# A change to a kernel

A Trainium2 kernel in raw Bass. Each change is traced through the code before it is run; then its result is given, and at the end why.

## The inputs

From the reference program:

~~~python
kernel_name = 'mk_perceiver_d4_seqx_r4_8d9d63'
~~~

The reference program's inputs, by name, type and shape:

~~~text
x: float32 [16, 64, 256]
ctx_1024: float32 [16, 1601, 256]
mask_Bx1x1xS2_fk0: float32 [16, 1, 1, 1601]
mask_BxS2_ik0: int32 [16, 1601]
L0_xattn_Wq: float32 [256, 256]
L0_xattn_bq: float32 [256]
L0_xattn_Wk: float32 [256, 256]
L0_xattn_bk: float32 [256]
L0_xattn_Wv: float32 [256, 256]
L0_xattn_bv: float32 [256]
L0_xattn_Wo: float32 [256, 256]
L0_xattn_bo: float32 [256]
L0_attn_qkv_w: float32 [768, 256]
L0_attn_proj_w: float32 [256, 256]
L0_attn_proj_b: float32 [256]
L0_attn_slopes: float32 [16]
L0_ffn_gate_w: float32 [64, 256]
L0_ffn_gate_bias: float32 [64]
L0_ffn_Wg: float32 [64, 176, 256]
L0_ffn_Wu: float32 [64, 176, 256]
L0_ffn_Wd: float32 [64, 256, 176]
L0_ffn_Sg: float32 [352, 256]
L0_ffn_Su: float32 [352, 256]
L0_ffn_Sd: float32 [256, 352]
L1_xattn_Wq: float32 [256, 256]
L1_xattn_bq: float32 [256]
L1_xattn_Wk: float32 [256, 256]
L1_xattn_bk: float32 [256]
L1_xattn_Wv: float32 [256, 256]
L1_xattn_bv: float32 [256]
L1_xattn_Wo: float32 [256, 256]
L1_xattn_bo: float32 [256]
L1_attn_Wq: float32 [256, 1024]
L1_attn_Wk: float32 [256, 1024]
L1_attn_Wv: float32 [256, 1024]
L1_attn_Wo: float32 [1024, 256]
L1_ffn_fast_b: float32 [16, 16]
L1_ffn_w_fc: float32 [1024, 256]
L1_ffn_w_proj: float32 [256, 1024]
L1_ffn_u: float32 [1024, 16]
L1_ffn_v: float32 [16, 256]
L1_ffn_gate: float32 []
L2_xattn_Wq: float32 [256, 256]
L2_xattn_bq: float32 [256]
L2_xattn_Wk: float32 [256, 256]
L2_xattn_bk: float32 [256]
L2_xattn_Wv: float32 [256, 256]
L2_xattn_bv: float32 [256]
L2_xattn_Wh: float32 [256, 256]
L2_xattn_bh: float32 [256]
L2_attn_lower_bound: float32 [256]
L2_attn_W_in: float32 [256, 768]
L2_attn_b_in: float32 [768]
L2_attn_W_out: float32 [256, 256]
L2_attn_b_out: float32 [256]
L2_attn_gamma: float32 [256]
L2_attn_beta: float32 [256]
L2_ffn_router_w: float32 [256, 14]
L2_ffn_w1: float32 [14, 256, 512]
L2_ffn_b1: float32 [14, 512]
L2_ffn_w2: float32 [14, 512, 256]
L2_ffn_b2: float32 [14, 256]
L3_xattn_Wq: float32 [256, 256]
L3_xattn_bq: float32 [256]
L3_xattn_Wk: float32 [256, 256]
L3_xattn_bk: float32 [256]
L3_xattn_Wv: float32 [256, 256]
L3_xattn_bv: float32 [256]
L3_xattn_Wo: float32 [256, 256]
L3_xattn_bo: float32 [256]
L3_attn_Wq: float32 [256, 256]
L3_attn_bq: float32 [256]
L3_attn_Wk: float32 [256, 256]
L3_attn_bk: float32 [256]
L3_attn_Wv: float32 [256, 256]
L3_attn_bv: float32 [256]
L3_ffn_W1: float32 [1024, 256]
L3_ffn_b1: float32 [1024]
L3_ffn_W2: float32 [256, 1024]
L3_ffn_b2: float32 [256]
L3_ffn_scale: float32 []
~~~

## The kernel

This version passes the check below. Parts that the changes do not touch are left out, as marked.

~~~python
from collections import namedtuple
from contextlib import ExitStack, contextmanager
import numpy as np
import concourse.bass as bass
from concourse import mybir
F32 = mybir.dt.float32
I32 = mybir.dt.int32
F32R = mybir.dt.float32r
ALU = mybir.AluOpType
ACT = mybir.ActivationFunctionType
AX = mybir.AxisListType
P = 128
B, S, D = 16, 64, 256
TOK = B * S
# ... lines 15 to 25 left out
def stage(nc, names):
    sems = [nc.alloc_semaphore(f"{n}_{nc.next_id()}") for n in names.split()]
# ... lines 28 to 32 left out
def spread(ap, shape):
    return ap.to_broadcast(list(shape))
# ... lines 35 to 37 left out
        self.ctx = ctx
# ... lines 39 to 62 left out
    def sb(self, name, shape, dt=F32, ctx=None):
        return (ctx or self.ctx).enter_context(self.nc.sbuf_tensor(name, shape, dt))
# ... lines 65 to 142 left out
def refresh(net, tag, add=None, query=None, xn=None):
# ... lines 144 to 146 left out
    with ExitStack() as mem, stage(nc, names) as (
# ... lines 148 to 170 left out
        if query:
            @block.sync
            def _(sp):
# ... lines 174 to 178 left out
                if mask:
                    sp.wait_ge(m_high, 1)
                    sp.wait_ge(m_low, 1)
                    sp.dma_start(query.m_rows, m_parts[:].bitcast(F32)).then_inc(stored, 16)
                    sp.wait_ge(stored, 16)
# ... lines 184 to 222 left out
        def _(dve):
            for t in range(TILES + 1):
# ... lines 225 to 243 left out
                if mask and t == MASK_AT:
                    dve.wait_ge(mask_in, 16)
                    if mask == "mask_f32":
                        nc.vector.tensor_scalar(m[:], m[:], -1e9, None, ALU.mult).then_inc(m_full, 1)
                    else:
                        nc.vector.tensor_scalar(m[:], m[:].bitcast(I32), 0.0, -3e38, ALU.is_equal, ALU.mult).then_inc(m_full, 1)
# ... lines 250 to 261 left out
        def _(act):
# ... lines 263 to 270 left out
            for t in range(TILES + LEAD):
# ... lines 272 to 275 left out
                if mask and t == MASK_AT + LEAD:
                    act.wait_ge(m_full, 1)
# ... lines 278 to 284 left out
def cross_attention(net, tag, wk, bk, wv, bv, qT, m_rows, ahead):
# ... lines 286 to 289 left out
    GROUPS = [(0, 4), (4, 7), (7, 10), (10, 13)]
    KEYS = [(lo * P, min(hi * P, CTX)) for lo, hi in GROUPS]
    CYCLES = 8
    TOTAL = B * CYCLES
    EVEN = CTX + CTX % 2
    VALUE_TILES = [(0, 1), (1, 3), (3, 5), (5, 7), (7, 8), (8, 10), (10, 11), (11, 13)]
    FIRST = GROUPS[1][1]
    PARTS = [(0, FIRST), (FIRST, KEY_TILES)]
    names = ("wv_in bias_in raw_in0 raw_in1 wk_high wk_low wv_high wv_low high_done low_done pad_set mask_in0 mask_in1 side_set shift_set "
             "sums_set q_staged m_full max_done z_step z_ready z_turned nm_ready s_full exp_done k_full k_taken v_full "
             "v_taken pv_full o_taken o_step out_ready")
    with ExitStack() as mem, stage(nc, names) as (
            block, wv_in, bias_in, raw_in0, raw_in1, wk_high, wk_low, wv_high, wv_low, high_done, low_done, pad_set, mask_in0, mask_in1,
            side_set, shift_set, sums_set, q_staged, m_full, max_done, z_step, z_ready, z_turned, nm_ready, s_full,
            exp_done, k_full, k_taken, v_full, v_taken, pv_full, o_taken, o_step, out_ready):
        raw_in, mask_in = (raw_in0, raw_in1), (mask_in0, mask_in1)
        wh = net.sb(tag + "_wh", [P, 2, KC, D], F32R, ctx=mem)
        wl = net.sb(tag + "_wl", [P, 2, KC, D], F32R, ctx=mem)
        col = net.sb(tag + "_bk", [P, KC], ctx=mem)
        bvb = net.sb(tag + "_bv", [P, D], ctx=mem)
        raw = net.sb(tag + "_raw", [P, CTX], ctx=mem)
        ch = net.sb(tag + "_ch", [P, 2, KC, EVEN], F32R, ctx=mem)
        cl = net.sb(tag + "_cl", [P, 2, KC, EVEN], F32R, ctx=mem)
# ... lines 313 to 327 left out
        sets = [[net.bank(4 * n + j) for j in range(4)] for n in range(2)]
# ... lines 329 to 335 left out
        def probabilities(j, lo, hi):
            if hi <= FIRST:
                return first_p[:, j, lo:hi]
            return second_p[:, j, lo - FIRST:hi - FIRST]
        def place(k):
# ... lines 341 to 358 left out
        def _(sp):
            def load_context(b, k):
                sp.dma_start(staged(b, k), d["ctxT"][bass.ds(b, 1), k].rearrange("o p n -> p (o n)")).then_inc(raw_in[k], 16)
# ... lines 362 to 369 left out
            if masked:
                sp.wait_ge(side_set, 1)
# ... lines 372 to 378 left out
            for b in range(B - 2):
# ... lines 380 to 382 left out
                if masked:
                    sp.wait_ge(s_full, CYCLES * b + CYCLES)
                    load_masks(b + 2, b % 2)
        @block.gpsimd
        def _(pool):
            if masked:
                nc.gpsimd.memset(side[:].bitcast(F32), 1.0).then_inc(side_set, 1)
            for u in range(2):
                nc.gpsimd.memset(v[:, u].rearrange("p t (h w) -> p (t h) w", w=WINDOW)[:, :, 16:32], 1.0).then_inc(sums_set, 1)
# ... lines 392 to 398 left out
        def _(pe):
            def wait_copied(k):
                if keyed(k):
                    pe.wait_ge(k_taken, k + CYCLES + 1)
                else:
                    if scored(k):
                        pe.wait_ge(exp_done, 4 * k + 4)
                    if shifted(k):
                        pe.wait_ge(nm_ready, k // 4 + 2)
# ... lines 408 to 411 left out
            def wait_exp(k, banks):
                if scored(k):
                    pe.wait_ge(exp_done, 4 * k + banks)
            def scores(k):
                b, c, g = place(k)
                u, mine = b % 2, sets[k % 2]
                if g == 0:
                    pe.wait_ge(nm_ready, 2 * b + c + 1)
                lo, hi = GROUPS[g]
                shift = nm[:, c].unsqueeze(1)
                if masked:
                    for t in range(lo, hi):
                        for j in range(4):
                            r = slice(32 * j, 32 * j + 4)
                            nc.tensor.matmul(mine[j][:, (t - lo) * P:(t - lo + 1) * P], side[r, u, t * P:(t + 1) * P],
                                             nm[r, c], start=(t == lo), stop=True, skip_group_check=(t > lo))
                else:
                    for j in range(4):
                        r = slice(32 * j, 32 * j + 4)
                        nc.tensor.matmul(mine[j][:, 0:(hi - lo) * P].rearrange("p (t q) -> p t q", q=P), ones_r[r],
                                         spread(shift[r], (4, hi - lo, P)), start=True, stop=True)
                for t in range(lo, hi):
                    n = P if t < KEY_TILES - 1 else LAST_KEYS
                    for j in range(4):
                        r = slice(32 * j, 32 * j + 32)
                        last = nc.tensor.matmul(mine[j][0:n, (t - lo) * P:(t - lo + 1) * P], kT[r, c, t * P:t * P + n],
                                                qb[r, u, c], start=False, stop=True, skip_group_check=True)
                last.then_inc(s_full, 1)
            def maxima(k):
                b, c, g = place(k + 5)
                u, into = b % 2, sets[1 - k % 2]
                if c == 0 and g == 0:
                    pe.wait_ge(q_staged, 2 * b + 2)
                    if masked:
                        pe.wait_ge(mask_in[u], 32 * (b - u) + 64)
                    pe.wait_ge(k_taken, CYCLES * b + 1)
                lo, hi = KEYS[g]
                if masked:
                    even = hi + hi % 2
                    for j in range(4):
                        r = slice(32 * j, 32 * j + 2)
                        nc.tensor.matmul(into[j][:, 0:even - lo], ones_r[r], side[r, u, lo:even], start=True, stop=True)
                for j in range(4):
                    r = slice(32 * j, 32 * j + 32)
                    last = nc.tensor.matmul(into[j][:, 0:hi - lo], qb[r, u, c], kT[r, c, lo:hi], start=not masked, stop=True,
                                            skip_group_check=masked)
                last.then_inc(m_full, 1)
            def weigh(k):
                half, part = (k // 2 - 1) // 2, (k // 2 - 1) % 2
                u, c, bank = half // KC % 2, half % KC, sets[k % 2][0]
                lo, hi = PARTS[part]
                for e in range(2):
                    for t in range(lo, hi):
                        w = P if t < KEY_TILES - 1 else LAST_KEYS
                        for j in range(4):
                            at = (4 * c + j) * WINDOW + 16 * e
                            last = nc.tensor.matmul(bank[32 * j:32 * j + 32, e * S:(e + 1) * S], v[0:w, u, t, at:at + 32],
                                                    probabilities(j, t, t + 1)[0:w, 0, e * S:(e + 1) * S],
                                                    start=(t == lo), stop=(t == hi - 1))
                last.then_inc(pv_full, 1)
            def project_v(k):
                n = k + 4
                u, bank = n // CYCLES % 2, sets[k % 2][value_bank(k)]
                if n == 0:
                    pe.wait_ge(wv_low, 1)
                lo, hi = VALUE_TILES[n % CYCLES]
                for t in range(lo, hi):
                    w = P if t < KEY_TILES - 1 else LAST_KEYS
                    for c in range(KC):
                        for m, (x, y) in enumerate(((ch, wh), (cl, wh), (ch, wl))):
                            last = nc.tensor.matmul(bank[0:w, (t - lo) * D:(t - lo + 1) * D], x[:, u, c, t * P:t * P + w],
                                                    y[:, 1, c, :], start=(c == m == 0), stop=(c == KC - 1 and m == 2))
                last.then_inc(v_full, 1)
            def project_k(k):
                b, c, g = place(k + CYCLES)
                u, bank = b % 2, sets[k % 2][key_bank(k)]
                if c == 0 and g == 0:
                    pe.wait_ge(low_done, 2 * b + 2)
                lo, hi = KEYS[g]
                hi += hi % 2
# ... lines 492 to 495 left out
                last.then_inc(k_full, 1)
            def cycle(k):
                if compared(k - 1):
                    pe.wait_ge(max_done, k + 5)
# ... lines 500 to 506 left out
                if weighed(k):
                    wait_exp(k, 1)
                    if not scored(k):
                        pe.wait_ge(exp_done, 4 * TOTAL)
# ... lines 511 to 516 left out
                if shifted(k):
                    wait_exp(k, 4)
                    pe.wait_ge(z_ready, k // 4 + 2)
                    nc.tensor.transpose(sets[k % 2][3][:, 0:P], z[:].rearrange("p j r -> p (j r)").bitcast(F32),
                                        net.ident[:]).then_inc(z_turned, 1)
# ... lines 522 to 526 left out
            pe.wait_ge(shift_set, 2 + masked)
            pe.wait_ge(sums_set, 2)
# ... lines 529 to 531 left out
        def _(dve):
            def take_max(k):
                unit = k + 5
                b, c, g = place(unit)
                lo, hi = KEYS[g]
                dve.wait_ge(m_full, unit + 1)
                nc.vector.tensor_reduce(pm[:, c, :, g], net.quads[1 - k % 2][:, :, 0:hi - lo], AX.X, ALU.max).then_inc(max_done, 1)
# ... lines 539 to 541 left out
                dve.wait_ge(max_done, unit + 1)
                nc.vector.tensor_reduce(negmax[:], pm[:, c], AX.X, ALU.max, negate=True).then_inc(z_step, 1)
                dve.wait_ge(z_step, 2 * half + 1)
                nc.vector.tensor_copy(z[:, :, 2], negmax[:]).then_inc(z_step, 1)
                dve.wait_ge(z_step, 2 * half + 2)
                nc.vector.tensor_tensor(z[:, :, 3], negmax[:], z[:, :, 2], ALU.subtract).then_inc(z_ready, 1)
# ... lines 548 to 560 left out
            def take_v(k):
                n = k + 4
                u, bank = n // CYCLES % 2, sets[k % 2][value_bank(k)]
                lo, hi = VALUE_TILES[n % CYCLES]
                dve.wait_ge(v_full, n + 1)
                for t in range(lo, hi):
                    w = P if t < KEY_TILES - 1 else LAST_KEYS
                    heads = v[0:w, u, t].rearrange("p (h x f) -> p h x f", x=3, f=16)[:, :, 0:3:2]
                    ins = nc.vector.tensor_tensor(
                        heads, bank[0:w, (t - lo) * D:(t - lo + 1) * D].rearrange("p (h e f) -> p h e f", e=2, f=16),
                        bvb[0:w].rearrange("p (h e f) -> p h e f", e=2, f=16), ALU.add)
                ins.then_inc(v_taken, 1)
# ... lines 573 to 592 left out
            def take_q(b):
                for e in range(2):
                    nc.vector.tensor_scalar(qb[:, b % 2, :, e * S:(e + 1) * S], qT[:, :, b * S:(b + 1) * S],
                                            net.parity[:, 12 + e:13 + e], None, ALU.mult).then_inc(q_staged, 1)
            def cycle(k):
                b, c, g = place(k)
# ... lines 599 to 610 left out
            nc.vector.tensor_copy(ones_r[:], net.ones[:]).then_inc(shift_set, 1)
            nc.vector.memset(z[:].bitcast(F32), 0.0).then_inc(shift_set, 1)
            if masked:
                dve.wait_ge(shift_set, 2)
                nc.vector.memset(z[:, :, 0:2].bitcast(F32), 1.0).then_inc(shift_set, 1)
# ... lines 616 to 626 left out
            dve.wait_ge(bias_in, 32)
            for k in range(-CYCLES, TOTAL + 2):
                cycle(k)
            dve.wait_ge(out_ready, B)
        @block.scalar
        def _(act):
            def exponents(k):
                lo, hi = GROUPS[k % 4]
                act.wait_ge(s_full, k + 1)
                for j in range(4):
                    nc.scalar.activation(probabilities(j, lo, hi).rearrange("p t q -> p (t q)"),
                                         sets[k % 2][j][:, 0:(hi - lo) * P], ACT.Exp).then_inc(exp_done, 1)
            def split_high(b, k):
                act.wait_ge(raw_in[k], 16 * b + 16 * (1 - k))
                nc.scalar.activation(ch[:, b % 2, k, 0:CTX], staged(b, k), ACT.Copy).then_inc(high_done, 1)
            def take_shift(k):
                act.wait_ge(z_turned, k // 4 + 2)
                nc.scalar.activation(nm[:, (k // 4 + 1) % KC], sets[k % 2][3][:, 0:P], ACT.Copy).then_inc(nm_ready, 1)
            def take_keys(k):
                _, c, g = place(k)
                lo, hi = KEYS[g]
                act.wait_ge(k_full, k + CYCLES + 1)
                nc.scalar.activation(kT[:, c, lo:hi], sets[k % 2][key_bank(k)][:, 0:hi - lo], ACT.Identity,
                                     bias=col[:, c:c + 1]).then_inc(k_taken, 1)
            def cycle(k):
                b, c, g = place(k)
# ... lines 653 to 669 left out
def self_attention(net, tag, width, chunks, wts, extra_bias, ahead):
    with ExitStack() as mem:
        F = chunks * P
        qT = net.sb(tag + "_qT", [P, chunks, TOK], ctx=mem)
        kT = net.sb(tag + "_kT", [P, chunks, TOK], ctx=mem)
# ... lines 675 to 721 left out
def rotary_moved(net, tag, chunks, wts, outs):
# ... lines 723 to 728 left out
    with ExitStack() as mem, stage(nc, names) as (
# ... lines 730 to 737 left out
        def table(r):
# ... lines 739 to 794 left out
def attend_pairs(net, tag, width, chunks, wv, extra_bias, qT, kT, ahead):
# ... lines 796 to 801 left out
    with ExitStack() as mem, stage(nc, names) as (
# ... lines 803 to 822 left out
        def place(h):
# ... lines 824 to 837 left out
        def _(pe):
            def scores(n):
# ... lines 840 to 854 left out
                last.then_inc(s_full, 1)
            def values(b):
# ... lines 857 to 860 left out
                last.then_inc(v_full, 1)
# ... lines 862 to 906 left out
        def _(dve):
            def shift_scores(n):
                u = n % 2
                dve.wait_ge(s_full, n + 1)
# ... lines 911 to 949 left out
        def _(act):
            def exps(n):
                act.wait_ge(soft, n + 1)
                nc.scalar.activation(sc[:, n % 2], sc[:, n % 2], ACT.Exp).then_inc(p_ready, 1)
# ... lines 954 to 960 left out
            for b in range(B):
                act.wait_ge(v_full, b + 1)
# ... lines 963 to 974 left out
def causal_attention(net, tag):
# ... lines 976 to 978 left out
    with ExitStack() as mem, stage(nc, names) as (
# ... lines 980 to 1006 left out
        def _(pe):
# ... lines 1008 to 1020 left out
            def value(t):
# ... lines 1022 to 1026 left out
                last.then_inc(v_full, 1)
            def score(t):
# ... lines 1029 to 1034 left out
                last.then_inc(s_full, 1)
# ... lines 1036 to 1067 left out
        def _(dve):
            def take_value(t):
                dve.wait_ge(v_full, t + 1)
                nc.vector.tensor_tensor(v[:, t], values[t], bvb[:], ALU.add).then_inc(v_ready, 1)
            def mask_scores(t):
                dve.wait_ge(s_full, t + 1)
# ... lines 1074 to 1133 left out
def route_groups(net, tag, score, left):
    nc, d = net.nc, net.dram
    E, G, K = 64, 8, 8
    with ExitStack() as mem, stage(nc, "w_in logits sig chain rw_ready") as (
# ... lines 1138 to 1150 left out
        def _(sp):
            sp.dma_start(w[:], d["gate_wT"].rearrange("(c p) n -> p c n", p=P)).then_inc(w_in, 16)
            sp.dma_start(gb[:], spread(d["gate_bias"], (P, E))).then_inc(w_in, 16)
            sp.dma_start(tri[:], spread(d["tri8"].unsqueeze(0), (P, G, G))).then_inc(w_in, 16)
# ... lines 1155 to 1167 left out
        def _(dve):
            done = [0]
            def link(ins):
                done[0] += 1
                ins.then_inc(chain, 1)
                dve.wait_ge(chain, done[0])
# ... lines 1174 to 1176 left out
            for t in range(TILES):
                for g in range(G):
                    ins = nc.vector.max(top[:, t, g], choice[:, t, g * 8:(g + 1) * 8])
# ... lines 1180 to 1183 left out
            link(nc.vector.tensor_tensor(choice[:].rearrange("p t (g e) -> p (t g) e", g=G),
                                         choice[:].rearrange("p t (g e) -> p (t g) e", g=G),
                                         spread(gs[:].rearrange("p t g -> p (t g)").unsqueeze(2), (P, TILES * G, 8)),
                                         ALU.mult))
            for t in range(TILES):
                ins = nc.vector.max(best[:, t], choice[:, t])
            link(ins)
            for t in range(TILES):
                ins = nc.vector.match_replace(left[:, t], best[:, t], choice[:, t], -3e38)
            link(ins)
            link(nc.vector.tensor_scalar(left[:], left[:], -3e38, None, ALU.is_equal))
# ... lines 1195 to 1198 left out
            link(nc.vector.tensor_tensor(score[:], score[:], spread(tot[:].unsqueeze(2), (P, TILES, E)), ALU.mult))
            nc.vector.tensor_scalar(score[:], score[:], 2.5, None, ALU.mult).then_inc(rw_ready, 1)
            dve.wait_ge(rw_ready, 1)
def routed_experts(net, tag, xn, score, mask, x_rows, y_rows):
    nc, d = net.nc, net.dram
    E, K = 64, 8
    GU, HID = 352, 88
    WIDTH = KC * GU + 2 * D
    SLOTS = 7
    X_RING, Y_RING, BACK = 8, 8, 4
    PAIRED = TILES * K
    SHARED = 2 * TILES
    UNITS = SHARED + ROUTED_TILES
    names = ("const_in shared_in rows_out counted totals_ready chain owner_ready owner_turned tiles_known ones_made ones_used index_known "
             "gu_full silu_done h_ready turned xT_ready h_turned hT_ready down_done shared_added y_ready weighted added "
             + " ".join(f"w_in{s}" for s in range(SLOTS)) + " " + " ".join(f"x_in{s}" for s in range(X_RING)) + " "
             + " ".join(f"stored{s}" for s in range(Y_RING)) + " " + " ".join(f"back{r}" for r in range(BACK)))
    with ExitStack() as mem, stage(nc, names) as (
            block, const_in, shared_in, rows_out, counted, totals_ready, chain, owner_ready, owner_turned, tiles_known, ones_made,
            ones_used, index_known, gu_full, silu_done, h_ready, turned, xT_ready, h_turned, hT_ready, down_done, shared_added, y_ready,
            weighted, added, *sems):
        w_in, sems = sems[:SLOTS], sems[SLOTS:]
        x_in, sems = sems[:X_RING], sems[X_RING:]
        stored, back = sems[:Y_RING], sems[Y_RING:]
        before = net.sb(tag + "_before", [P, P], ctx=mem)
# ... lines 1224 to 1228 left out
        base = net.sb(tag + "_base", [P, E], ctx=mem)
        begun = net.sb(tag + "_begun", [P, E], ctx=mem)
        owner = net.sb(tag + "_owner", [P, 1], ctx=mem)
        owner_i = net.sb(tag + "_owneri", [1, P], I32, ctx=mem)
        spot = net.sb(tag + "_spot", [P, TILES, E], ctx=mem)
        slot = net.sb(tag + "_slot", [P, TILES, K], ctx=mem)
        slot_i = net.sb(tag + "_sloti", [P, 3, PAIRED], I32, ctx=mem)
        place = net.sb(tag + "_place", [P, 2, PAIRED], ctx=mem)
        pair = net.sb(tag + "_pair", [P, PAIRED + 2 * P], ctx=mem)
        of_tile = net.sb(tag + "_oftile", [P, 2, K, P], ctx=mem)
        of_row = net.sb(tag + "_ofrow", [P, 2, K, P], ctx=mem)
        to_pair = net.sb(tag + "_topair", [P, P], I32, ctx=mem)
        spare = net.sb(tag + "_spare", [P, P], ctx=mem)
        to_token = net.sb(tag + "_totoken", [P, P], I32, ctx=mem)
        eq = net.sb(tag + "_eq", [P, 2, K, E], ctx=mem)
        weight = net.sb(tag + "_weight", [P, TILES, K], ctx=mem)
        ws = net.sb(tag + "_ws", [P, 2, WIDTH], ctx=mem)
        w = net.sb(tag + "_w", [P, SLOTS, WIDTH], ctx=mem)
        xt = net.sb(tag + "_xt", [P, X_RING, D], ctx=mem)
        xT = net.sb(tag + "_xT", [P, 2, KC, P], ctx=mem)
        g = net.sb(tag + "_g", [P, 2, 2 * HID], ctx=mem)
# ... lines 1250 to 1252 left out
        yt = net.sb(tag + "_yt", [P, BACK, K, D], ctx=mem)
# ... lines 1254 to 1257 left out
        table = net.bank(0)[:, 0:P]
# ... lines 1259 to 1265 left out
        def _(sp):
            def load_weights(j):
                e = sp.value_load(owner_i[0:1, j:j + 1], min_val=0, max_val=E - 1)
                sp.dma_start(w[:, j % SLOTS], d["L0_pack"][bass.ds(e, 1)].rearrange("o p n -> p (o n)")).then_inc(w_in[j % SLOTS], 16)
            sp.dma_start(before[:], d["before"]).then_inc(const_in, 16)
            sp.dma_start(const[:], d["sort_rows"]).then_inc(const_in, 16)
            sp.dma_start(pair[:], d["pair_rows"]).then_inc(const_in, 16)
            sp.dma_start(ws[:], d["L0_shared"].rearrange("s p n -> p s n")).then_inc(shared_in, 16)
            sp.dma_start(x_rows.rearrange("(t p) n -> p t n", p=P), xn[:]).then_inc(rows_out, 16)
# ... lines 1275 to 1280 left out
            for s in range(Y_RING):
                sp.wait_ge(stored[s], 16 * uses(Y_RING, s))
            for t in range(TILES):
                if t >= BACK:
                    sp.wait_ge(added, K * (t - BACK + 2 - t % 2))
                rows = y_rows[t * P * K:(t + 1) * P * K, :].rearrange("(p k) n -> p (k n)", p=P)
                sp.dma_start(yt[:, t % BACK].rearrange("p k n -> p (k n)"), rows).then_inc(back[t % BACK], 16)
        @block.gpsimd
        def _(pool):
            def gather(j):
                s = j % X_RING
                if j >= X_RING:
                    pool.wait_ge(turned, j - X_RING + 1)
                pool.indirect_dma_start(xt[:, s], None, x_rows, bass.IndirectOffsetOnAxis(ap=to_token[:, j:j + 1], axis=0)).then_inc(x_in[s], 16)
            def scatter(j):
                s = j % Y_RING
                pool.wait_ge(y_ready, j + 1)
                pool.indirect_dma_start(y_rows, bass.IndirectOffsetOnAxis(ap=to_pair[:, j:j + 1], axis=0), y[:, s],
                                        None).then_inc(stored[s], 16)
            nc.gpsimd.memset(xt[:], 0.0).then_inc(rows_out, 1)
            pool.wait_ge(rows_out, 17)
            pool.wait_ge(index_known, 1)
            for j in range(X_RING):
                gather(j)
            for j in range(ROUTED_TILES):
                if j + X_RING < ROUTED_TILES:
                    gather(j + X_RING)
                scatter(j)
        @block.tensor
        def _(pe):
            def turn(n):
                j = n - SHARED
                pe.wait_ge(x_in[j % X_RING], 16 * (j // X_RING + 1))
                if j >= 2:
                    pe.wait_ge(xT_ready, j - 1)
                for c in range(KC):
                    last = nc.tensor.transpose(x_ps[j % 2][:, c * P:(c + 1) * P], xt[:, j % X_RING, c * P:(c + 1) * P], net.ident[:])
# ... lines 1318 to 1351 left out
            def index(t):
                pe.wait_ge(ones_made, 2 * t + 2)
                for k in range(K):
# ... lines 1355 to 1376 left out
        def _(dve):
            done = [0]
            def link(ins):
                done[0] += 1
                ins.then_inc(chain, 1)
                dve.wait_ge(chain, done[0])
# ... lines 1383 to 1389 left out
            link(nc.vector.tensor_tensor(steps[:], spread(pre[:, TILES].unsqueeze(2), (P, E, 8)),
                                         spread(edges.unsqueeze(1), (P, E, 8)), ALU.is_gt))
# ... lines 1392 to 1401 left out
            link(nc.vector.tensor_tensor(spot[:], spot[:], spread(base[:].unsqueeze(1), (P, TILES, E)), ALU.add))
            link(nc.vector.tensor_tensor(spot[:], spot[:], mask[:], ALU.mult))
            for t in range(TILES):
                ins = nc.vector.max(slot[:, t], spot[:, t])
            link(ins)
            link(nc.vector.tensor_scalar(slot_i[:, 0], slot[:].rearrange("p t k -> p (t k)"), -1.0, None, ALU.add))
            nc.vector.tensor_scalar(slot_i[:, 1], slot_i[:, 0], 7, None, ALU.logical_shift_right).then_inc(chain, 1)
            link_two = nc.vector.tensor_scalar(slot_i[:, 2], slot_i[:, 0], P - 1, None, ALU.bitwise_and)
            done[0] += 1
            link(link_two)
            link(nc.vector.tensor_copy(place[:], slot_i[:, 1:3]))
            dve.wait_ge(owner_turned, 1)
            nc.vector.tensor_scalar(owner_i[:], count[0:1, 0:P], -1.0, None, ALU.add).then_inc(tiles_known, 1)
            def ones(t):
                if t >= 2:
                    dve.wait_ge(ones_used, t - 1)
                for k in range(K):
                    n = t * K + k
                    ins = nc.vector.tensor_scalar(of_tile[:, t % 2, k], pair[:, PAIRED:PAIRED + P], place[:, 0, n:n + 1], pair[:, n:n + 1],
                                                  ALU.is_equal, ALU.mult)
                ins.then_inc(ones_made, 1)
                nc.vector.tensor_tensor(of_row[:, t % 2], spread(pair[:, PAIRED:PAIRED + P].unsqueeze(1), (P, K, P)),
                                        spread(place[:, 1, t * K:(t + 1) * K].unsqueeze(2), (P, K, P)), ALU.is_equal).then_inc(ones_made, 1)
            def index():
                dve.wait_ge(ones_used, TILES)
                link(nc.vector.scalar_tensor_tensor(spare[:], table, 0.0, pair[:, PAIRED + P:], ALU.is_equal, ALU.mult))
                link(nc.vector.scalar_tensor_tensor(to_pair[:], table, -1.0, spare[:], ALU.add, ALU.add))
                nc.vector.tensor_scalar(to_token[:], to_pair[:], 3, TOK - 1, ALU.logical_shift_right, ALU.bitwise_and).then_inc(index_known, 1)
            def take_rows(n):
                j = n - SHARED
                dve.wait_ge(turned, j + 1)
                if j >= 2:
                    dve.wait_ge(gu_full, n - 1)
                nc.vector.tensor_copy(xT[:, j % 2], x_ps[j % 2][:, 0:D].rearrange("p (c n) -> p c n", c=KC)).then_inc(xT_ready, 1)
            def multiply(n):
                dve.wait_ge(silu_done, n + 1)
# ... lines 1438 to 1440 left out
            def take_output(n):
# ... lines 1442 to 1447 left out
                if j >= Y_RING:
                    dve.wait_ge(stored[j % Y_RING], 16 * (j // Y_RING))
                nc.vector.tensor_copy(y[:, j % Y_RING], y_ps[o % 2][:, 0:D]).then_inc(y_ready, 1)
            def find_weights(t):
                u = t % 2
                link(nc.vector.tensor_tensor(eq[:, u], spread(spot[:, t].unsqueeze(1), (P, K, E)),
                                             spread(slot[:, t].unsqueeze(2), (P, K, E)), ALU.is_equal))
                link(nc.vector.tensor_tensor(eq[:, u], eq[:, u], spread(score[:, t].unsqueeze(1), (P, K, E)), ALU.mult))
# ... lines 1456 to 1471 left out
            for n in range(TILES * K):
                t, k = 2 * (n // (2 * K)) + n % 2, n // 2 % K
# ... lines 1474 to 1479 left out
            dve.wait_ge(added, TILES * K)
# ... lines 1481 to 1497 left out
def top1_experts(net, tag, xn, x_rows, y_rows):
    nc, d = net.nc, net.dram
    E, FC = 14, 4
    o_2, o_b1, o_b2 = KC * FC * P, KC * FC * P + FC * D, KC * FC * P + FC * D + FC
    SLOTS = 6
# ... lines 1503 to 1507 left out
    with ExitStack() as mem, stage(nc, names) as (
            block, router_in, const_in, zero_set, cleared, logits, chain, shifted, ex, weighted, counted, cum_full,
            tiles_known, slots_known, scattered, turned, xT_ready, h_full, h_ready, y_full, y_ready, stored, added, *sems):
        w_in, x_in, back = sems[:SLOTS], sems[SLOTS:-TILES], sems[-TILES:]
        rt = net.sb(tag + "_gw", [P, KC, E], ctx=mem)
        before = net.sb(tag + "_before", [P, P], ctx=mem)
# ... lines 1514 to 1537 left out
        xt = net.sb(tag + "_xt", [P, TOP1_TILES, D], ctx=mem)
# ... lines 1539 to 1547 left out
        def _(sp):
            sp.dma_start(rt[:], d["router_w"].rearrange("(c p) n -> p c n", p=P)).then_inc(router_in, 16)
            sp.dma_start(const[:], spread(d["sort_const"], (P, E + 8 + TOP1_TILES))).then_inc(const_in, 16)
            sp.dma_start(tri[:], spread(d["tri14"].unsqueeze(0), (P, E, E))).then_inc(const_in, 16)
            sp.dma_start(before[:], d["before"]).then_inc(const_in, 16)
            sp.wait_ge(zero_set, 1)
            sp.dma_start(x_rows.rearrange("(j p) n -> p j n", p=P), spread(zero[:].unsqueeze(1), (P, TOP1_TILES, D))).then_inc(
                cleared, 16)
            sp.wait_ge(tiles_known, 1)
            for j in range(TOP1_TILES + SLOTS):
                if j >= SLOTS:
                    n = j - SLOTS
                    sp.wait_ge(y_ready, n + 1)
                    sp.dma_start(y_rows[n * P:(n + 1) * P, :], y[:, n]).then_inc(stored, 16)
                if j < TOP1_TILES:
                    s = j % SLOTS
                    e = sp.value_load(owner_i[0:1, j:j + 1], min_val=0, max_val=E - 1)
                    sp.dma_start(w[:, s], d["L2_pack"][bass.ds(e, 1)].rearrange("o p n -> p (o n)")).then_inc(w_in[s], 16)
            sp.wait_ge(stored, 16 * TOP1_TILES)
        @block.gpsimd
        def _(pool):
# ... lines 1569 to 1574 left out
            pool.wait_ge(stored, 16 * TOP1_TILES)
            for t in range(TILES):
                pool.indirect_dma_start(yt[:, t, :], None, y_rows,
                                        bass.IndirectOffsetOnAxis(ap=slot_i[:, t:t + 1], axis=0)).then_inc(back[t], 16)
        @block.tensor
        def _(pe):
            def turn(j):
                pe.wait_ge(x_in[j // PART], 16)
# ... lines 1583 to 1626 left out
        def _(dve):
            done = [0]
            def link(ins):
                done[0] += 1
                ins.then_inc(chain, 1)
                dve.wait_ge(chain, done[0])
# ... lines 1633 to 1682 left out
        def _(act):
            act.wait_ge(shifted, 1)
            nc.scalar.activation(pr[:], pr[:], ACT.Exp).then_inc(ex, 1)
            act.wait_ge(scattered, 16 * TILES)
            for n in range(TOP1_TILES // PART):
                rows = x_rows[n * PART * P:(n + 1) * PART * P, :].rearrange("(j p) n -> p j n", p=P)
                act.dma_start(xt[:, n * PART:(n + 1) * PART], rows).then_inc(x_in[n], 16)
            for j in range(TOP1_TILES):
# ... lines 1691 to 1693 left out
                for c in range(FC):
                    ins = nc.scalar.activation(h[:, j % 2, c], h_ps[j % 2][:, c * P:(c + 1) * P], ACT.Gelu,
                                               bias=w[:, j % SLOTS, o_b1 + c:o_b1 + c + 1])
                ins.then_inc(h_ready, 1)
# ... lines 1698 to 1702 left out
def ternary_hidden(net, tag, wprT):
    nc, d = net.nc, net.dram
    R = 16
    MAGIC = 12582912.0
# ... lines 1707 to 1709 left out
    with ExitStack() as mem, stage(nc, names) as (
# ... lines 1711 to 1740 left out
        def _(dve):
            done = [0]
            def link(ins):
                done[0] += 1
                ins.then_inc(chain, 1)
                dve.wait_ge(chain, done[0])
            def rounded(n, h):
# ... lines 1748 to 1753 left out
                for t in range(s.start, s.stop):
                    ins = nc.vector.tensor_scalar(q[n][:, t], w[n][:, t], rs[n][:, t:t + 1], MAGIC, ALU.mult, ALU.add)
# ... lines 1756 to 1957 left out
def lora_ffn(net, tag, out):
# ... lines 1959 to 1961 left out
    with ExitStack() as mem, stage(nc, names) as (
# ... lines 1963 to 1987 left out
        def _(sp):
# ... lines 1989 to 1996 left out
            for t in range(TILES):
                sp.wait_ge(added, t + 1)
                sp.dma_start(out[t * P:(t + 1) * P, :], net.x[:, t, :]).then_inc(stored, 16)
            sp.wait_ge(stored, 16 * TILES)
# ... lines 2001 to 2136 left out
def heads_reshaped(net, tag, scratch):
    nc, d = net.nc, net.dram
    names = "turned taken stored loaded turned_back taken_back"
    with ExitStack() as mem, stage(nc, names) as (block, turned, taken, stored, loaded, turned_back, taken_back):
# ... lines 2141 to 2143 left out
        def _(sp):
            for t in range(TILES):
                sp.wait_ge(taken, t + 1)
                for e in range(2):
                    sp.dma_start(scratch[2 * t + e].rearrange("h s f -> s h f"),
                                 a[e * S:(e + 1) * S, t, :].rearrange("p (h f) -> p h f", f=16)).then_inc(stored, 16)
            sp.wait_ge(stored, 32 * TILES)
# ... lines 2151 to 2171 left out
                act.wait_ge(turned_back, t + 1)
                nc.scalar.activation(net.actT[:, 0:KC, t * P:(t + 1) * P],
                                     net.bank(t)[:, 0:D].rearrange("p (c n) -> p c n", c=KC), ACT.Copy).then_inc(taken_back, 1)
def program(nc, dram, out, only=None):
    with ExitStack() as ctx:
        net = Net(nc, dram, ctx)
        scratch = nc.dram_tensor("heads_scratch", (B, HEADS, S, 16), F32, kind="Internal").ap()
        routed_x = nc.dram_tensor("routed_x", (TOK, D), F32, kind="Internal").ap()
        routed_y = nc.dram_tensor("routed_y", (TOK * 8 + P * P, D), F32, kind="Internal").ap()
        x_rows, y_rows = (nc.dram_tensor(n, (TOP1_TILES * P, D), F32, kind="Internal").ap() for n in ("x_rows", "y_rows"))
        m_rows = nc.dram_tensor("mask_rows", (B, 2, CTX), F32, kind="Internal").ap()
        load_all(net)
        def query(layer, mask=None):
            pre = f"L{layer}_xattn_"
            return Query(pre + "Wq", pre + "bq", pre + "Wk", mask, m_rows)
        def xattn(layer, wo, bo, masked):
            pre = f"L{layer}_xattn_"
# ... lines 2189 to 2195 left out
        with ExitStack() as mem:
# ... lines 2197 to 2200 left out
            routed_experts(net, "e0", xn, score, mask, routed_x, routed_y)
# ... lines 2202 to 2219 left out
        with ExitStack() as mem:
            xn = net.sb("nf2_xn", [P, TILES, D], ctx=mem)
            refresh(net, "nf2", add=Add("L2_attn_W_out", "L2_attn_b_out", KC, net.xnT), xn=xn)
            top1_experts(net, "e2", xn, x_rows, y_rows)
# ... lines 2224 to 2232 left out
ROUTED_TILES = (TOK * 8 + 64 * (P - 1)) // P
TOP1_TILES = (TOK + 14 * (P - 1)) // P
# ... lines 2235 to 2247 left out
def arrange(a):
# ... lines 2249 to 2252 left out
    o["ctxT"] = np.ascontiguousarray(a["ctx_1024"].transpose(0, 2, 1).reshape(B, KC, P, CTX))
    o["mask_f32"] = np.ascontiguousarray(a["mask_Bx1x1xS2_fk0"].reshape(B, CTX))
    o["mask_int"] = np.ascontiguousarray(a["mask_BxS2_ik0"])
    o["ident"] = np.eye(P, dtype=f)
    o["stack2"] = np.concatenate([np.eye(S, dtype=f)] * 2)
    p = np.arange(P)
    o["swap16"] = np.eye(P, dtype=f)[p ^ 16]
    o["parity"] = np.stack([(p // 16 % 2 == 0) * 0.25, (p // 16 % 2 == 1) * 0.25, (p < 64) * 0.125, (p >= 64) * 0.125]
                           + [(p // 16 == m) * 0.25 for m in range(8)]
                           + [p // 16 % 2 == 0, p // 16 % 2 == 1], 1).astype(f)
# ... lines 2263 to 2273 left out
    def value_columns(m, layer):
        m = m.reshape(D, HEADS, -1)
        return np.ascontiguousarray(np.stack([m[:, b].reshape(D, -1) for b in blocks[layer]]))
    def output_rows(m, layer):
        return np.ascontiguousarray(m.reshape(HEADS, -1, D)[sum(blocks[layer], [])].reshape(-1, D))
# ... lines 2279 to 2281 left out
    heads = np.arange(16).reshape(2, 4, 2).transpose(1, 0, 2).reshape(-1)
    o["slopes"] = row(a["L0_attn_slopes"][heads])
    pos = np.arange(S, dtype=f)
    diff = pos[None, :] - pos[:, None]
    o["L1_v"] = value_columns(np.ascontiguousarray(a["L1_attn_Wv"]), "L1")
    o["a0_dist"] = np.concatenate([np.minimum(diff, 0.0) * 8.0] * 2).astype(f)
# ... lines 2288 to 2291 left out
    o["a1_dist"] = np.concatenate([np.where(np.abs(diff) <= S // 4, 0.0, NEG)] * 2).astype(f)
# ... lines 2293 to 2296 left out
    def by_expert(gate, up, down):
        n = gate.shape[0]
        both = np.concatenate([gate.transpose(0, 2, 1), up.transpose(0, 2, 1)], 2).reshape(n, KC, P, 352)
        both = both.transpose(0, 2, 1, 3).reshape(n, P, -1)
        rows = down.transpose(0, 2, 1).reshape(n, 2, 88, D).transpose(0, 2, 1, 3).reshape(n, 88, -1)
        return np.concatenate([both, np.pad(rows, ((0, 0), (0, P - 88), (0, 0)))], 2).astype(f)
    o["L0_pack"] = by_expert(a["L0_ffn_Wg"], a["L0_ffn_Wu"], a["L0_ffn_Wd"])
    o["L0_shared"] = by_expert(a["L0_ffn_Sg"].reshape(2, 176, D), a["L0_ffn_Su"].reshape(2, 176, D),
                               a["L0_ffn_Sd"].reshape(D, 2, 176).transpose(1, 0, 2))
    pairs = 8 * np.arange(TOK).reshape(TILES, P, 1) + np.arange(1, 9)
    o["pair_rows"] = np.concatenate([pairs.transpose(1, 0, 2).reshape(P, -1), np.tile(np.arange(P), (P, 1)),
                                      8 * TOK + 1 + p[:, None] + P * np.arange(P)], 1).astype(f)
    o["sort_rows"] = np.concatenate([np.tile(P * np.arange(8), (P, 1)), p[:, None]], 1).astype(f)
    w1 = a["L2_ffn_w1"].reshape(14, KC, P, 512).transpose(0, 2, 1, 3).reshape(14, P, -1)
    w2 = a["L2_ffn_w2"].reshape(14, 4, P, D).transpose(0, 2, 1, 3).reshape(14, P, -1)
    b1 = a["L2_ffn_b1"].reshape(14, 4, P).transpose(0, 2, 1)
    b2 = np.repeat(a["L2_ffn_b2"].reshape(14, 1, D), P, 1)
    o["L2_pack"] = np.ascontiguousarray(np.concatenate([w1, w2, b1, b2], 2).astype(f))
    o["sort_const"] = np.concatenate([14 - np.arange(14), P * np.arange(8), np.arange(TOP1_TILES)]).astype(f).reshape(1, -1)
    o["before"] = np.triu(np.ones((P, P), f), 1)
    o["router_w"] = np.ascontiguousarray(a["L2_ffn_router_w"])
    o["L1_ffn_w_fc"], o["L1_ffn_w_proj"] = (np.ascontiguousarray(a["L1_ffn_" + n]) for n in ("w_fc", "w_proj"))
    o["L1_ffn_v"], o["L1_ffn_fbT"], o["L1_ffn_uT"] = np.ascontiguousarray(a["L1_ffn_v"]), T(a["L1_ffn_fast_b"]), T(a["L1_ffn_u"])
    o["L1_ffn_gate"] = a["L1_ffn_gate"].reshape(1, 1)
    split = lambda m: m.reshape(*m.shape[:-1], -1, P, 2)
    o["L2_attn_W_in"] = np.ascontiguousarray(np.moveaxis(split(a["L2_attn_W_in"]), -1, -2).reshape(D, 6 * P))
    o["L2_attn_b_in"] = np.ascontiguousarray(np.moveaxis(split(a["L2_attn_b_in"]), -1, -2).reshape(6, P).T)
    for n, k in (("lower_bound", "lb"), ("gamma", "gamma"), ("beta", "beta")):
        o["L2_attn_" + k] = np.ascontiguousarray(a["L2_attn_" + n].reshape(P, 2))
    o["L2_attn_W_out"] = np.ascontiguousarray(a["L2_attn_W_out"].reshape(P, 2, D).transpose(1, 0, 2).reshape(D, D))
# ... lines 2327 to 2332 left out
    o["causal"] = np.where((blk[:, None] == blk[None, :]) & (q[None, :] <= q[:, None]), 0.0, NEG).astype(f)
    o["L3_ffn_W1T"], o["L3_ffn_W2T"] = T(a["L3_ffn_W1"]), T(a["L3_ffn_W2"])
    o["L3_ffn_b1"], o["L3_ffn_b2"] = _columns(a["L3_ffn_b1"], 8), row(a["L3_ffn_b2"])
    o["L3_ffn_scale"] = a["L3_ffn_scale"].reshape(1, 1)
    o["own_rows"] = (p[:, None] % 32 // 4 == np.arange(HALF)[None, :] // S).astype(f)
    o["own_tile"] = (p[:, None] % 8 // 4 == p[None, :] // S).astype(f)
    o["m4"] = (p[:, None] % 4 == np.arange(4)[None, :]).astype(f)
    return o
def kernel(**inputs):
# ... lines 2342 to 2345 left out
    for name, v in arrange({k: np.asarray(v) for k, v in inputs.items()}).items():
        arrays["in_" + name] = v
        dram[name] = nc.dram_tensor("in_" + name, v.shape, mybir.dt.from_np(v.dtype), kind="ExternalInput").ap()
    out = nc.dram_tensor("out_x", (TOK, D), F32, kind="ExternalOutput").ap()
    program(nc, dram, out)
    r = run(nc, [arrays], core_ids=[0])
    return r.results[0]["out_x"].reshape(B, S, D)
~~~

## The check

Each version is built for the chip and then run in the instruction-level simulator with its race detector on. The run must end, and the outputs must be finite and agree with the reference within bounds. A version can fail by a data race, a semaphore race, a deadlock, NaN or inf, wrong values, a read of memory that it has not written, or a refusal by the build. The simulator fills memory that was never written with NaN and refuses most reads of bytes that still belong to an earlier tile.

## Change 1, to the kernel above

~~~diff
--- before.py
+++ after.py
@@ -296,11 +296,11 @@
     FIRST = GROUPS[1][1]
     PARTS = [(0, FIRST), (FIRST, KEY_TILES)]
     names = ("wv_in bias_in raw_in0 raw_in1 wk_high wk_low wv_high wv_low high_done low_done pad_set mask_in0 mask_in1 side_set shift_set "
-             "sums_set q_staged m_full max_done z_step z_ready z_turned nm_ready s_full exp_done k_full k_taken v_full "
+             "sums_set q_staged m_full max_done z_step z_ready z_turned nm_ready s_begun s_full exp_done k_full k_taken v_full "
              "v_taken pv_full o_taken o_step out_ready")
     with ExitStack() as mem, stage(nc, names) as (
             block, wv_in, bias_in, raw_in0, raw_in1, wk_high, wk_low, wv_high, wv_low, high_done, low_done, pad_set, mask_in0, mask_in1,
-            side_set, shift_set, sums_set, q_staged, m_full, max_done, z_step, z_ready, z_turned, nm_ready, s_full,
+            side_set, shift_set, sums_set, q_staged, m_full, max_done, z_step, z_ready, z_turned, nm_ready, s_begun, s_full,
             exp_done, k_full, k_taken, v_full, v_taken, pv_full, o_taken, o_step, out_ready):
         raw_in, mask_in = (raw_in0, raw_in1), (mask_in0, mask_in1)
         wh = net.sb(tag + "_wh", [P, 2, KC, D], F32R, ctx=mem)
@@ -436,6 +436,8 @@
                         r = slice(32 * j, 32 * j + 32)
                         last = nc.tensor.matmul(mine[j][0:n, (t - lo) * P:(t - lo + 1) * P], kT[r, c, t * P:t * P + n],
                                                 qb[r, u, c], start=False, stop=True, skip_group_check=True)
+                        if j == 0 and t == hi - 2:
+                            last.then_inc(s_begun, 1)
                 last.then_inc(s_full, 1)
             def maxima(k):
                 b, c, g = place(k + 5)
@@ -632,8 +634,14 @@
         def _(act):
             def exponents(k):
                 lo, hi = GROUPS[k % 4]
+                act.wait_ge(s_begun, k + 1)
+                mid = hi - 1
+                nc.scalar.activation(probabilities(0, lo, mid).rearrange("p t q -> p (t q)"),
+                                     sets[k % 2][0][:, 0:(mid - lo) * P], ACT.Exp)
                 act.wait_ge(s_full, k + 1)
-                for j in range(4):
+                nc.scalar.activation(probabilities(0, mid, hi).rearrange("p t q -> p (t q)"),
+                                     sets[k % 2][0][:, (mid - lo) * P:(hi - lo) * P], ACT.Exp).then_inc(exp_done, 1)
+                for j in range(1, 4):
                     nc.scalar.activation(probabilities(j, lo, hi).rearrange("p t q -> p (t q)"),
                                          sets[k % 2][j][:, 0:(hi - lo) * P], ACT.Exp).then_inc(exp_done, 1)
             def split_high(b, k):
~~~

### Trace

1. The diff, hunk by hunk.
 - Hunk 1 adds `s_begun` to `names` and, at the same position, to the unpacked tuple of `cross_attention`.
 - Hunk 2, in PE `scores(k)`: the matmul with `j == 0 and t == hi - 2` increments `s_begun` by 1. It writes `mine[0]`, that is `sets[k % 2][0]`.
 - Hunk 3, in ACT `exponents(k)`: a wait on `s_begun >= k + 1`, then an Exp over columns `0:(mid - lo) * P` of `sets[k % 2][0]` into `probabilities(0, lo, mid)` with no increment. Then come the old wait on `s_full`, an Exp over the remaining columns of the same bank with `exp_done` +1, and the loop over j = 1..3.

2. Names and tuple. In both lists `s_begun` stands between `nm_ready` and `s_full`, so every later name still receives its own semaphore. One more handle is allocated by `alloc_semaphore` for this stage. The stage lists 33 names before the change and 34 after it; the Trainium skill's overview states 256 hardware semaphores per core, of which some are reserved. What other code holds at that moment is in left-out lines, but one more is small. Nothing fails here.

3. Does `s_begun` count to `k + 1`? `GROUPS = [(0, 4), (4, 7), (7, 10), (10, 13)]`. The value `hi - 2` is 2, 5, 8, 11, each inside its range, so the increment fires exactly once per `scores(k)`. For k = 0 the value becomes 1, for k = 63 it becomes 64, and for the last k = 127 (B * CYCLES = 128) it becomes 128. ACT waits for 1, 64 and 128. One engine increments, one waits, and the value only rises. Is a matmul given two increments? `last.then_inc(s_full, 1)` falls on t = hi - 1, j = 3, a different instruction from t = hi - 2, j = 0. No double update and no ambiguous wait.

4. Can the new wait hang? `s_begun` for k comes before `s_full` for k in the same PE stream, with only matmuls between them and no wait. ACT therefore waits for something that comes earlier than what it waited for before. No new cycle.

5. Does `exp_done` keep its count? Before: four increments per k. Now: one on the second part of j = 0, and three for j = 1..3, so four. `wait_exp(k, 1)` means bank 0 of k is finished: `exp_done >= 4k + 1`. The first part carries no increment, but it precedes the second part on ScalarE, whose queue is strict FIFO by the Trainium skill's PSUM page. The increment stands on the last of the two reads of bank 0, so later PE reuse of that bank is held behind both. This count closes.

6. Operands. For group (0, 4), mid = 3: first part columns 0:384, destination `first_p[:, 0, 0:3]`, 3 tiles of 128. Second part columns 384:512, destination `first_p[:, 0, 3:4]`. For (4, 7), mid = 6: columns 0:256 then 256:384. For (10, 13), mid = 12: `probabilities(0, 10, 12)` has hi = 12 > FIRST = 7, so `second_p[:, 0, 3:5]`, then `second_p[:, 0, 5:6]`. For (4, 7) both calls have hi <= 7, so both select `first_p`. Shapes agree, and the parts together cover exactly what the old instruction covered. ScalarE may read PSUM.

7. Could the earlier write to the probabilities overtake a `weigh` still reading them? `weigh(2)` has part 0, tiles 0..6, from exponents 0 and 1; `exponents(4)` overwrites tiles 0..3. PE's signal for that is now inside `scores(4)`, before it was at its end. PE finishes matmuls in program order, so a weigh of cycle 2 precedes either signal. `weigh(4)` reads `second_p`, while `exponents(4)` writes `first_p`, so the order of those two inside cycle 4 does not matter. `weigh(6)`, part 0, reads `first_p` again, before `exponents(8)`. No overlap from this.

8. Is the data read by the first part final? For bank 0 the shift matmuls come first (masked: t = lo..hi-1 for j; unmasked: one per j), then the accumulating matmuls with t outer and j inner. Tiles lo..hi-2 of bank 0 are complete when t = hi - 2, j = 0 completes, and the increment sits on that matmul itself, so it fires on completion. For k = 0: columns 0:128, 128:256 and 256:384 are final when `s_begun` is 1. The values read are right as bytes; no later `start=True` clears them.

9. What does PE do after that increment? For k = 0 the remaining issue order is: t = 2, j = 1 (bank 1); t = 2, j = 2 (bank 2); t = 2, j = 3 (bank 3); t = 3, j = 0 writing `mine[0][0:n, 384:512]`; then t = 3, j = 1..3. The fourth of these writes bank 0. `sets = [[net.bank(4 * n + j) ...` gives bank 0 for k even and bank 4 for k odd, one bank per j. So is anything between ACT's first Exp, which reads bank 0 columns 0:384 on all partitions, and PE's write to bank 0 columns 384:512? ACT's only wait before that read is `s_begun`; PE has no wait between t = hi - 2 and t = hi - 1 in `scores`. Nothing orders the two.

10. Do the disjoint columns save it? The Trainium skill's PSUM page says that a TensorE write and a ScalarE read in one bank and the same 32-partition quadrant collide whether the bytes are the same or the columns are disjoint; it asks for a semaphore guard by bank x quadrant, not by address. Here n = 128 for t = 3, so the write covers quadrants 0..3, and the read covers all 128 partitions as well. The same bank and all four quadrants are shared.

11. Is the overlap real in time? After the signal PE has three 128-column matmuls ahead of the bank 0 write, roughly 56 ns apiece warm or 107 ns cold. ACT's Exp of 384 columns from PSUM lasts several hundred ns. The write falls around or within that read. For k = 1 the group (4, 7) repeats the pattern on bank 4: read columns 0:256, write columns 256:384. For the last k = 127, group (10, 13), t = 12 writes `LAST_KEYS` partitions of bank 4, still sharing at least the first quadrant. The old code avoided all this because the Exp of bank 0 waited for `s_full`, after every write of `scores(k)`.

12. The remaining places, briefly. Banks 1..3 are still read only after `s_full`. The second part of bank 0 also waits for `s_full`. `take_max` and `maxima` use the other set, `sets[1 - k % 2]`, unaffected by the split.

13. Weighing. Counts, shapes and data values all hold, so neither a hang nor wrong bytes is met first. The fault that stands is in steps 9 to 11: from the first `scores` on, ScalarE reads bank 0 of the set while TensorE writes the same bank in the same quadrants, with no semaphore between them. The forecast is that the race detector reports this as a PSUM bank conflict in the first cross-attention cycle.

Verdict before the run: it fails with a data race (chance of passing: 7 in 100).

### Result

The version failed with a data race.

~~~text
PsumBankConflict: PSUM bank conflict (core 0): Activation READ(banks0) and the earlier PE WRITE(banks0) both use PSUM bank 0, partitions 0-31, and nothing orders them: the earlier instruction is PE instruction #152 and engine Activation is only synchronized with PE instructions through #148.
Prior Instruction I-613 :  PE Matmult out=[dt.float32@banks0_set+384:[[2048, 128], [1, 128]]] in=[dt.float32@x0_q_set:[[512, 32], [1, 128]], dt.float32@x0_kT_set+384:[[3202, 32], [1, 128]]] start_tensor_calc=False stop_tensor_calc=True tile_size=(32, 128) tile_position=(0, 0) 
Current Instruction I-10656 : ACT Activation wait:S[s_begun_314]>=1 out=[dt.float32@x0_pe_set:[[3584, 128], [1, 384]]] in=[dt.float32@banks0_set:[[2048, 128], [1, 384]], 0, 1, 0] func=ActivationFunctionType.Exp 
~~~

## Trying a fix

Step 9 found this fault. PE #148 is t = 2, j = 0, which raises `s_begun_314`; #152 writes `banks0_set+384`, unordered with Activation's 384-column read. The signal must move to bank 0's last write, t = hi - 1, j = 0, still ahead of `s_full`.

~~~diff
--- before.py
+++ after.py
@@ -437,5 +437,5 @@
                         last = nc.tensor.matmul(mine[j][0:n, (t - lo) * P:(t - lo + 1) * P], kT[r, c, t * P:t * P + n],
                                                 qb[r, u, c], start=False, stop=True, skip_group_check=True)
-                        if j == 0 and t == hi - 2:
+                        if j == 0 and t == hi - 1:
                             last.then_inc(s_begun, 1)
                 last.then_inc(s_full, 1)
~~~

After the moved signal `scores(k)` writes only banks 1 to 3 of its set, so both Exps of bank 0 follow its last write. The count stays one per k, and `s_full` stays on j = 3, another instruction. PE reuse of bank 0 still rests on `exp_done`, whose increment follows both reads on ScalarE. What remains is a left-out wait that relied on `s_full`; the printed order makes that unlikely. Chance of passing: 92 in 100.

The patched version passed the check.

The pass confirms that raising `s_begun` at t = hi - 1, j = 0 orders both bank 0 Exps after that bank's last write; it does not settle behaviour on a chip, where the patched version was not run. This cures the fault. Given up is the first Exp's overlap with the four matmuls from t = hi - 2, j = 1 through t = hi - 1, j = 0, so the lead over `s_full` falls from seven matmuls to three. The second part of bank 0 still waits for `s_full`, more order than that bank needs.

## Why change 1 failed

The Trainium skill's PSUM page gives the rule: a TensorE write and a ScalarE read of one bank and 32-partition quadrant collide even at disjoint columns. Before the change, `act.wait_ge(s_full, k + 1)` held every Exp behind the last matmul of `scores(k)`. Where the two accesses overlap in time on a chip, the page measures error 1004 and mostly wrong data for colliding reads.

The trace in hindsight. Steps 9 and 10 decided it, and they hold. The counts recomputed hold too: 33 and 34 names, hi - 2 of 2, 5, 8, 11, four `exp_done` increments, banks 0 and 4. Step 11's 56 and 107 ns are the skill's bf16 figures, while the message shows float32 operands, so that timing was a guess and was not needed for the finding. Step 7 rested on the left-out calls inside PE's `cycle`, and step 11's last trip on the left-out `LAST_KEYS`. The failing run settles the PSUM question only. The patched version ran to its end with the new semaphore, still raised once per `scores(k)`, and with the split Exp, which bears out the counts of steps 3 and 5.

To carry over. When a PSUM read is moved ahead of the end of its producer's matmul sequence, check whether any later matmul of that sequence writes the same bank and quadrant before a wait on that read; finished columns alone do not make the read safe.
